# A change to a kernel

A Trainium2 kernel in Tile for eight cores. Each change is traced through the code before it is run; then its result is given, and at the end why.

## The inputs

From the reference program:

~~~python
kernel_name = 'mk_seq_preln_d1_jaxref_r8_29f8b2'
~~~

The reference program's inputs, by name, type and shape, before any split over the cores:

~~~text
L0_attn_x: bfloat16 [32, 256, 128]
L0_attn_in_proj_w: bfloat16 [512, 128]
L0_attn_conv_w: bfloat16 [256, 256, 4]
L0_attn_conv_b: bfloat16 [256]
L0_attn_dt_w: bfloat16 [256, 256]
L0_attn_dt_b: bfloat16 [256]
L0_attn_A_log: bfloat16 [256, 16]
L0_attn_D: bfloat16 [256]
L0_attn_B_w: bfloat16 [16, 256]
L0_attn_C_w: bfloat16 [16, 256]
L0_attn_out_w: bfloat16 [128, 256]
L0_ffn_sg_w: bfloat16 [256, 128]
L0_ffn_su_w: bfloat16 [256, 128]
L0_ffn_sd_w: bfloat16 [128, 256]
L0_ffn_router_w: bfloat16 [8, 128]
L0_ffn_routing_bias: bfloat16 [8]
L0_ffn_wg: bfloat16 [8, 256, 128]
L0_ffn_wu: bfloat16 [8, 256, 128]
L0_ffn_wd: bfloat16 [8, 128, 256]
~~~

## The kernel

This version passes the check below.

~~~python
import contextlib
import concourse.bass as bass
from concourse import mybir
from concourse.masks import make_identity
F32 = mybir.dt.float32
FR = mybir.dt.float32r
BF = mybir.dt.bfloat16
F16 = mybir.dt.float16
ALU = mybir.AluOpType
ACT = mybir.ActivationFunctionType
ENG = mybir.EngineType
PSUM = bass.MemoryType.PSUM
DRAM = bass.MemoryType.DRAM
GB = (1, 2, 1)
B0 = (0, 1, 3)
NG = len(GB)
S = 256
NS = 16
LOOK = 11
def input_shard_spec():
    return {"L0_attn_x": (("core_a", "core_b", "hbm"), None, None)}
def kernel(tc, ins, outs):
    nc = tc.nc
    out = outs[0]
    g_ = lambda n: ins["L0_attn_" + n]
    f_ = lambda n: ins["L0_ffn_" + n]
    x = g_("x")
    st = contextlib.ExitStack()
    with st:
        cp = st.enter_context(tc.tile_pool(name="const", bufs=1))
        wp = st.enter_context(tc.tile_pool(name="work", bufs=3))
        dp = st.enter_context(tc.tile_pool(name="dram", bufs=1, space=DRAM))
        psy = st.enter_context(tc.tile_pool(name="psy", bufs=2, space=PSUM))
        psb = st.enter_context(tc.tile_pool(name="psb", bufs=2, space=PSUM))
        psa = st.enter_context(tc.tile_pool(name="psa", bufs=1, space=PSUM))
        psm = st.enter_context(tc.tile_pool(name="psm", bufs=3, space=PSUM))
        def ps(name="pm", dt=F32, n=512):
            return psm.tile([128, n], dt, name=name, tag="pm")
        xs = [cp.tile([128, GB[g], 2, 128], BF, name=f"xs{g}") for g in range(NG)]
        def load_x(g):
            nc.sync.dma_start(out=xs[g][:].rearrange("k b p d -> k b (p d)"),
                              in_=x[B0[g]:B0[g] + GB[g]].rearrange("b (k p) d -> k b (p d)", p=2))
        cwb = wp.tile([128, 2, 2, 1024], BF, name="cwb", tag="wb", bufs=1)
        cw = cwb[:, 0]
        win = cp.tile([128, 4, 128], BF, name="win")
        dtw = cp.tile([128, 2, 256], BF, name="dtw")
        bcw = cp.tile([16, 2, 256], BF, name="bcw")
        alog = cp.tile([128, 2, NS], BF, name="alog")
        vec = cp.tile([128, 3, 2], BF, name="vec")
        outw = cp.tile([128, 256], BF, name="outw")
        rwn = cp.tile([8, 128], BF, name="rwn")
        rb = cp.tile([128, 8], BF, name="rb")
        wn = cp.tile([128, 3, 9, 256], BF, name="wn", tag="wn")
        cwsrc = g_("conv_w")[:, :, :].rearrange("(o p) i k -> p o (i k)", p=128)
        nc.scalar.dma_start(out=cwb[:, 0, 0], in_=cwsrc[:, 0])
        nc.sync.dma_start(out=cwb[:, 0, 1], in_=cwsrc[:, 1])
        nc.scalar.dma_start(out=win[:], in_=g_("in_proj_w")[:, :].rearrange("(o p) d -> p o d", p=128))
        load_x(0)
        nc.scalar.dma_start(out=dtw[:], in_=g_("dt_w")[:, :].rearrange("(o p) i -> p o i", p=128))
        nc.sync.dma_start(out=bcw[:, 0], in_=g_("B_w")[:, :])
        nc.sync.dma_start(out=bcw[:, 1], in_=g_("C_w")[:, :])
        with nc.allow_non_contiguous_dma(reason="small"):
            for i, n in enumerate(("conv_b", "dt_b", "D")):
                nc.gpsimd.dma_start(out=vec[:, i, :], in_=g_(n)[:].rearrange("(o p) -> p o", p=128))
        nc.sync.dma_start(out=alog[:], in_=g_("A_log")[:, :].rearrange("(o p) n -> p o n", p=128))
        def late_loads():
            for g in range(1, NG):
                load_x(g)
            nc.sync.dma_start(out=outw[:], in_=g_("out_w")[:, :])
            wgn = wn[:, 0].rearrange("p e (o h) -> p e o h", o=2)
            wun = wn[:, 1].rearrange("p e (o h) -> p e o h", o=2)
            wdn = wn[:, 2]
            nc.sync.dma_start(out=rwn[:], in_=f_("router_w")[:, :])
            nc.sync.dma_start(out=rb[:], in_=f_("routing_bias")[:].unsqueeze(0).to_broadcast([128, 8]))
            nc.sync.dma_start(out=wgn[:, 8], in_=f_("sg_w")[:, :].rearrange("(o p) h -> p o h", p=128))
            nc.sync.dma_start(out=wun[:, 8], in_=f_("su_w")[:, :].rearrange("(o p) h -> p o h", p=128))
            nc.sync.dma_start(out=wdn[:, 8], in_=f_("sd_w")[:, :])
            nc.sync.dma_start(out=wgn[:, 0:8], in_=f_("wg")[:, :, :].rearrange("e (o p) h -> p e o h", p=128))
            nc.sync.dma_start(out=wun[:, 0:8], in_=f_("wu")[:, :, :].rearrange("e (o p) h -> p e o h", p=128))
            nc.sync.dma_start(out=wdn[:, 0:8], in_=f_("wd")[:, :, :].rearrange("e h i -> h e i"))
        idf = cp.tile([128, 128], F32, name="idf")
        make_identity(nc, idf[:])
        idb = cp.tile([128, 128], BF, name="idb")
        idh = cp.tile([128, 128], F16, name="idh")
        idr = cp.tile([128, 128], FR, name="idr")
        nc.vector.tensor_copy(idb[:], idf[:])
        nc.vector.tensor_copy(idr[:], idf[:])
        nc.vector.tensor_copy(idh[:], idf[:])
        ones1 = cp.tile([128, 512], BF, name="ones1")
        nc.vector.memset(ones1[:], 1.0)
        eps1 = cp.tile([128, 128], BF, name="eps1")
        nc.vector.memset(eps1[:], 1e-6 / 128)
        nhalf = cp.tile([128, 4], F32, name="nhalf")
        nc.gpsimd.memset(nhalf[:], -0.5)
        xT = [cp.tile([128, GB[g], S + 4], FR, name=f"xT{g}") for g in range(NG)]
        for g in range(NG):
            nc.gpsimd.memset(xT[g][:].bitcast(F32), 0.0)
        vecf = cp.tile([128, 3, 2], F32, name="vecf")
        nc.vector.tensor_copy(vecf[:], vec[:])
        dtb2 = cp.tile([128, 2], F32, name="dtb2")
        nc.vector.tensor_scalar(out=dtb2[:], in0=vecf[:, 1], scalar1=0.5, scalar2=None, op0=ALU.mult)
        A = cp.tile([128, 2, NS], F32, name="A")
        nc.scalar.activation(A[:], alog[:], ACT.Exp)
        nc.vector.tensor_scalar(out=A[:], in0=A[:], scalar1=-1.0, scalar2=None, op0=ALU.mult)
        diagD = cp.tile([128, 2, 128], FR, name="diagD")
        cwT = cwb[:, 1].rearrange("p a (k o) -> p a k o", k=4)
        Wc = cp.tile([128, 4, 256], FR, name="Wc")
        dtwT = cp.tile([128, 2, 256], FR, name="dtwT")
        wzT = cp.tile([128, 256], FR, name="wzT")
        bT = cp.tile([128, 2, 16], FR, name="bT")
        cT = cp.tile([128, 2, 128], FR, name="cT")
        nc.gpsimd.memset(cT[:].bitcast(F32), 0.0)
        def prep_mamba():
            cwv = cw.rearrange("p o (i k) -> p o i k", k=4)
            for it in range(2):
                pt = ps("pt", BF, 1024)
                for o in range(2):
                    for k in range(4):
                        c = (k * 2 + o) * 128
                        nc.tensor.transpose(pt[:, c:c + 128], cwv[:, o, it * 128:(it + 1) * 128, k], idb[:])
                d = cwT[:, it].rearrange("p k o -> p (k o)")
                nc.scalar.copy(out=d[:, 0:512], in_=pt[:, 0:512])
                nc.vector.tensor_copy(d[:, 512:1024], pt[:, 512:1024])
            for kk in range(2):
                pc = ps()
                for k2 in range(2):
                    k = kk * 2 + k2
                    for it in range(2):
                        nc.tensor.matmul(pc[:, k2 * 256:(k2 + 1) * 256], lhsT=win[:, it, :], rhs=cwT[:, it, k, :],
                                         start=(it == 0), stop=(it == 1))
                d = Wc[:, kk * 2:kk * 2 + 2].rearrange("p k o -> p (k o)")
                if kk == 0:
                    nc.scalar.copy(out=d, in_=pc[:])
                else:
                    nc.vector.tensor_copy(d, pc[:])
        def prep_mamba2():
            pt = ps("pt", BF, 1024)
            for it in range(2):
                for o in range(2):
                    c = (it * 2 + o) * 128
                    nc.tensor.transpose(pt[:, c:c + 128], dtw[:, o, it * 128:(it + 1) * 128], idb[:])
            for it in range(2):
                for s in range(2):
                    c = 512 + (it * 2 + s) * 16
                    nc.tensor.transpose(pt[:, c:c + 16], bcw[:, s, it * 128:(it + 1) * 128], idb[0:16, 0:16])
            nc.vector.tensor_copy(dtwT[:].rearrange("p a b -> p (a b)"), pt[:, 0:512])
            bcv = pt[:, 512:576].rearrange("p (a s n) -> p a s n", a=2, s=2)
            nc.scalar.copy(out=bT[:], in_=bcv[:, :, 0, :])
            nc.scalar.copy(out=cT[:, :, 0:16], in_=bcv[:, :, 1, :])
        def prep_z():
            pt = ps("pt", BF, 1024)
            for o in range(2):
                nc.tensor.transpose(pt[:, o * 128:128 + o * 128], win[:, 2 + o, :], idb[:])
            nc.scalar.copy(out=wzT[:], in_=pt[:, 0:256])
            for o in range(2):
                nc.vector.tensor_scalar(out=diagD[:, o, :], in0=idf[:], scalar1=vecf[:, 2, o:o + 1], scalar2=None, op0=ALU.mult)
        wgT = cp.tile([128, 9, 256], BF, name="wgT")
        wuT = cp.tile([128, 9, 256], BF, name="wuT")
        wdT = cp.tile([128, 9, 2, 128], BF, name="wdT")
        outwT = cp.tile([128, 2, 128], FR, name="outwT")
        rwT = cp.tile([128, 8], F32, name="rwT")
        def prep_ffn():
            pt = ps("pt", BF, 1024)
            for it in range(2):
                nc.tensor.transpose(pt[:, it * 128:it * 128 + 128], outw[:, it * 128:it * 128 + 128], idb[:])
            nc.tensor.transpose(pt[:, 256:264], rwn[:], idb[0:8, 0:8])
            nc.scalar.mul(out=outwT[:].rearrange("p a b -> p (a b)"), in_=pt[:, 0:256], mul=0.5)
            nc.scalar.copy(out=rwT[:], in_=pt[:, 256:264])
            yield
            for w_, dst in enumerate((wgT, wuT, wdT)):
                s3 = wn[:, w_].rearrange("p e (o h) -> p (e o) h", o=2)
                d2 = dst[:].rearrange("p e i -> p (e i)") if dst is not wdT else dst[:].rearrange("p e o h -> p (e o h)")
                for c0 in range(0, 18, 6):
                    pt = ps("pt", BF, 1024)
                    for i in range(6):
                        nc.tensor.transpose(pt[:, i * 128:(i + 1) * 128], s3[:, c0 + i, :], idb[:])
                    nc.scalar.copy(out=d2[:, c0 * 128:(c0 + 6) * 128], in_=pt[:, 0:768])
                    yield
        TT = [GB[g] * S for g in range(NG)]
        u = [cp.tile([128, 2, TT[g]], FR, name=f"u{g}") for g in range(NG)]
        dt = [cp.tile([128, 2, TT[g]], F32, name=f"dt{g}") for g in range(NG)]
        sz = [cp.tile([128, 2, TT[g]], F32, name=f"sz{g}") for g in range(NG)]
        dtuT = [cp.tile([128, 2 * GB[g], 256], FR, name=f"dtuT{g}") for g in range(NG)]
        BT = [cp.tile([128, 2 * GB[g], 16], F32, name=f"BT{g}") for g in range(NG)]
        drow = [dp.tile([16, TT[g]], F16, name=f"drow{g}") for g in range(NG)]
        dw = [dp.tile([8, TT[g]], F16, name=f"dw{g}") for g in range(NG)]
        mine = [cp.tile([128, GB[g], 2, 128], BF, name=f"mine{g}") for g in range(NG)]
        Cb = [None] * NG
        ev_all = []
        CQ = 2
        def layernorm(g, src, dst, name):
            nt = 2 * GB[g]
            stt = wp.tile([128, nt, 6], F32, name=f"st{name}", tag="st")
            mv = wp.tile([128, nt, 2], F32, name=f"mv{name}", tag="mv")
            for i in range(nt):
                nc.vector.bn_stats(out=stt[:, i, :], in_=src(i))
            for i in range(nt):
                nc.vector.bn_aggr(out=mv[:, i, :], in_=stt[:, i, :])
            rs = wp.tile([128, nt], F32, name=f"rs{name}", tag="rs")
            nc.vector.tensor_scalar(out=rs[:], in0=mv[:, :, 1], scalar1=1e-5, scalar2=None, op0=ALU.add)
            nc.gpsimd.tensor_tensor(out=rs[:], in0=rs[:], in1=nhalf[:, 0:nt], op=ALU.pow)
            yield
            for i in range(nt):
                nc.vector.tensor_scalar(out=dst[:, i, :], in0=src(i), scalar1=mv[:, i, 0:1], scalar2=rs[:, i:i + 1],
                                        op0=ALU.subtract, op1=ALU.mult)
            yield
        def front_x(g):
            nb, nt = GB[g], 2 * GB[g]
            xl = wp.tile([128, nt, 128], FR, name=f"xl{g}", tag="xl", bufs=1)
            yield from layernorm(g, lambda i: xs[g][:, i // 2, i % 2, :], xl, f"a{g}")
            pt = ps()
            for i in range(nt):
                nc.tensor.matmul(pt[:, i * 128:(i + 1) * 128], lhsT=xl[:, i, :], rhs=idr[:], start=True, stop=True)
            ptv = pt[:, 0:nt * 128].rearrange("d (b p k) -> d b k p", b=nb, p=2)
            nc.scalar.copy(out=xT[g][:, :, 4:S + 4].rearrange("d b (k p) -> d b k p", p=2), in_=ptv)
            yield
        def load_c(g):
            q = len(Cb[g])
            if q < NS // CQ:
                t = wp.tile([128, CQ, TT[g]], F16, name=f"Cb{g}_{q}", tag="Cb", bufs=6)
                nc.sync.dma_start(out=t[:], in_=drow[g][CQ * q:CQ * q + CQ, :].unsqueeze(0).to_broadcast([128, CQ, TT[g]]))
                Cb[g].append(t)
        def front(g):
            nb, nt, T = GB[g], 2 * GB[g], TT[g]
            for o in range(2):
                pu = ps()
                for k in range(4):
                    nc.tensor.matmul(pu[:, 0:T], lhsT=Wc[:, k, o * 128:(o + 1) * 128],
                                     rhs=xT[g][:, :, 1 + k:1 + k + S], start=(k == 0), stop=(k == 3))
                nc.scalar.activation(u[g][:, o, :], pu[:, 0:T], ACT.Identity, bias=vecf[:, 0, o:o + 1])
            yield
            dth = wp.tile([128, 2, T], F32, name=f"dth{g}", tag="t4", bufs=2)
            for o in range(2):
                pd = ps()
                for it in range(2):
                    nc.tensor.matmul(pd[:, 0:T], lhsT=dtwT[:, it, o * 128:(o + 1) * 128], rhs=u[g][:, it, :], start=(it == 0), stop=(it == 1))
                nc.scalar.activation(dth[:, o, :], pd[:, 0:T], ACT.Tanh, scale=0.5, bias=dtb2[:, o:o + 1])
            yield
            pb = ps()
            for i in range(nt):
                for it in range(2):
                    nc.tensor.matmul(pb[:, i * 16:(i + 1) * 16], lhsT=u[g][:, it, i * 128:(i + 1) * 128], rhs=bT[:, it, :],
                                     start=(it == 0), stop=(it == 1))
            nc.scalar.copy(out=BT[g][:].rearrange("p a n -> p (a n)"), in_=pb[:, 0:nt * 16])
            pc = ps()
            for it in range(2):
                nc.tensor.matmul(pc[:, 0:T], lhsT=cT[:, it, :], rhs=u[g][:, it, :], start=(it == 0), stop=(it == 1))
            crow = wp.tile([16, T], F16, name=f"crow{g}", tag="th", bufs=2)
            nc.scalar.copy(out=crow[:], in_=pc[0:16, 0:T])
            nc.sync.dma_start(out=drow[g][:], in_=crow[:])
            Cb[g] = []
            for q in range(2):
                load_c(g)
            yield
            for o in range(2):
                nc.vector.tensor_scalar(out=dth[:, o], in0=dth[:, o], scalar1=0.5, scalar2=0.5, op0=ALU.mult, op1=ALU.add)
                nc.vector.tensor_scalar(out=dt[g][:, o], in0=dth[:, o], scalar1=1e-4, scalar2=1.0, op0=ALU.max, op1=ALU.min)
            dtu = wp.tile([128, 2, T], FR, name=f"dtu{g}", tag="t4", bufs=2)
            for o in range(2):
                nc.vector.tensor_tensor(out=dtu[:, o], in0=dt[g][:, o], in1=u[g][:, o].bitcast(F32), op=ALU.mult)
            for o in range(2):
                nc.vector.memset(dt[g][:, o].rearrange("p (b t) -> p b t", t=S)[:, :, 0:1], 1e30)
            yield
            for h in range(nb):
                pt = ps()
                for i2 in range(2):
                    for o in range(2):
                        c = (i2 * 2 + o) * 128
                        nc.tensor.matmul(pt[:, c:c + 128], lhsT=dtu[:, o, (2 * h + i2) * 128:(2 * h + i2 + 1) * 128], rhs=idr[:],
                                         start=True, stop=True)
                nc.scalar.copy(out=dtuT[g][:, 2 * h:2 * h + 2, :].rearrange("p a d -> p (a d)"), in_=pt[:])
            yield
        def zpath(g):
            T = TT[g]
            for o in range(2):
                pz = ps()
                nc.tensor.matmul(pz[:, 0:T], lhsT=wzT[:, o * 128:(o + 1) * 128], rhs=xT[g][:, :, 4:S + 4], start=True, stop=True)
                th = wp.tile([128, T], F32, name="th", tag="th", bufs=2)
                nc.scalar.activation(th[:], pz[:, 0:T], ACT.Tanh, scale=0.5)
                nc.vector.scalar_tensor_tensor(out=sz[g][:, o, :], in0=th[:], scalar=1.0, in1=pz[:, 0:T], op0=ALU.add, op1=ALU.mult)
            yield
        def units(g):
            return [(g, n, o) for n in range(NS) for o in ((None,) if GB[g] == 1 else (0, 1))]
        allu = [q for g in range(NG) for q in units(g)]
        atile = {}
        def exp_unit(i):
            g, n, o = allu[i]
            t = wp.tile([128, 512], F32, name="a", tag="a", bufs=LOOK + 3)
            if o is None:
                for o2 in range(2):
                    nc.scalar.activation(t[:, o2 * S:(o2 + 1) * S], dt[g][:, o2, :], ACT.Exp, scale=A[:, o2, n:n + 1])
            else:
                nc.scalar.activation(t[:], dt[g][:, o, :], ACT.Exp, scale=A[:, o, n:n + 1])
            atile[i] = t
        diag = {}
        Yt = {}
        def diag_unit(g, n):
            nt = 2 * GB[g]
            t = wp.tile([128, nt, 128], FR, name="diag", tag="diag", bufs=4)
            nc.gpsimd.affine_select(out=t[:], in_=BT[g][:, :, n].unsqueeze(2).to_broadcast([128, nt, 128]), pattern=[[0, nt], [-1, 128]],
                                    compare_op=ALU.is_equal, fill=0.0, base=0, channel_multiplier=1)
            diag[(g, n)] = t
        def start_y(g):
            if GB[g] == 1:
                t = psy.tile([128, 512], F32, name=f"Y{g}", tag="Y")
                Yt[(g, None)] = t
                for o in range(2):
                    nc.tensor.matmul(t[:, o * S:(o + 1) * S], lhsT=diagD[:, o, :], rhs=u[g][:, o, :], start=(o == 0), stop=False,
                                     skip_group_check=True)
            else:
                for o in range(2):
                    t = psy.tile([128, 512], F32, name=f"Y{g}_{o}", tag="Y")
                    Yt[(g, o)] = t
                    nc.tensor.matmul(t[:], lhsT=diagD[:, o, :], rhs=u[g][:, o, :], start=True, stop=False, skip_group_check=True)
        pbt, hct = {}, {}
        DV = lambda i: i % 5 == 4
        def prod_b(i):
            g, n, o = allu[i]
            if (g, n) not in diag:
                diag_unit(g, n)
            dg = diag[(g, n)]
            pb = psb.tile([128, 512], F32, name="pb", tag="pb")
            pbt[i] = pb
            nc.tensor.matmul(pb[:], lhsT=eps1[:], rhs=ones1[:], start=True, stop=False, skip_group_check=True)
            c = 0
            for o2 in ((0, 1) if o is None else (o,)):
                for j in range(2 * GB[g]):
                    nc.tensor.matmul(pb[:, c:c + 128], lhsT=dtuT[g][:, j, o2 * 128:(o2 + 1) * 128], rhs=dg[:, j, :],
                                     start=False, stop=(c == 384), skip_group_check=True)
                    c += 128
        def scan_unit(i):
            g, n, o = allu[i]
            while len(Cb[g]) < min(NS // CQ, n // CQ + 4):
                load_c(g)
            dv = DV(i)
            h = wp.tile([128, 512], F16 if dv else F32, name="h", tag="h")
            nc.vector.tensor_tensor_scan(out=h[:], data0=atile.pop(i)[:], data1=pbt.pop(i)[:], initial=0.0, op0=ALU.mult, op1=ALU.add)
            hC = wp.tile([128, 512], F16 if dv else FR, name="hC", tag="hC", bufs=4)
            cb = Cb[g][n // CQ][:, n % CQ, :]
            eng = nc.vector if dv else nc.gpsimd
            if o is None:
                eng.tensor_tensor(out=hC[:].rearrange("p (o t) -> p o t", o=2), in0=h[:].rearrange("p (o t) -> p o t", o=2),
                                  in1=cb.unsqueeze(1).to_broadcast([128, 2, S]), op=ALU.mult)
            else:
                eng.tensor_tensor(out=hC[:], in0=h[:], in1=cb, op=ALU.mult)
            hct[i] = hC
        def add_y(i):
            g, n, o = allu[i]
            nc.tensor.matmul(Yt[(g, o)][:], lhsT=idh[:] if DV(i) else idr[:], rhs=hct.pop(i)[:], start=False, stop=(n == NS - 1), skip_group_check=True)
        def post(g):
            nb, nt, T = GB[g], 2 * GB[g], TT[g]
            tail = g == NG - 1
            yz = wp.tile([128, 2, nb, 2, 128], FR, name=f"yz{g}", tag="t4", bufs=2)
            for o in range(2):
                src = Yt[(g, None)][:, o * S:(o + 1) * S] if nb == 1 else Yt[(g, o)][:]
                nc.vector.tensor_tensor(out=yz[:, o].rearrange("q b p k -> q b k p"), in0=src.rearrange("q (b k p) -> q b k p", b=nb, p=2),
                                        in1=sz[g][:, o, :].rearrange("q (b k p) -> q b k p", b=nb, p=2), op=ALU.mult)
            yield
            px = ps()
            for i in range(nt):
                for o in range(2):
                    nc.tensor.matmul(px[:, i * 128:(i + 1) * 128], lhsT=yz[:, o, i // 2, i % 2, :], rhs=outwT[:, o, :],
                                     start=(o == 0), stop=(o == 1))
            x1 = wp.tile([128, nt, 128], F32, name=f"x1_{g}", tag="x1", bufs=2)
            nc.vector.tensor_tensor(out=x1[:].rearrange("k i d -> k (i d)"), in0=px[:, 0:nt * 128],
                                    in1=xs[g][:].rearrange("k b p d -> k (b p d)"), op=ALU.add)
            xt = wp.tile([128, nt, 128], F32, name=f"xt{g}", tag="xt", bufs=1)
            yield
            yield from layernorm(g, lambda i: x1[:, i, :], xt, f"b{g}")
            pt = ps()
            for i in range(nt):
                nc.tensor.transpose(pt[:, i * 128:(i + 1) * 128], xt[:, i, :], idf[:])
            xtF = wp.tile([128, T], F32, name=f"xtF{g}", tag="xtF", bufs=1)
            nc.vector.tensor_copy(xtF[:], pt[:, 0:T])
            xtT = wp.tile([128, T], F16, name=f"xtT{g}", tag="xtT", bufs=2)
            nc.scalar.copy(out=xtT[:], in_=pt[:, 0:T])
            pr = ps()
            for i in range(nt):
                nc.tensor.matmul(pr[:, i * 8:(i + 1) * 8], lhsT=xtF[:, i * 128:(i + 1) * 128], rhs=rwT[:], start=True, stop=True)
            lg = wp.tile([128, nt, 8], F32, name=f"lg{g}", tag="lg")
            nc.vector.tensor_tensor(out=lg[:], in0=pr[:, 0:nt * 8].rearrange("p (a b) -> p a b", b=8), in1=rb[:].unsqueeze(1).to_broadcast([128, nt, 8]), op=ALU.add)
            pp = wp.tile([128, nt, 8], F32, name=f"pp{g}", tag="pp")
            nc.scalar.activation(pp[:], lg[:], ACT.Tanh, scale=0.5)
            yield
            nc.vector.tensor_scalar(out=pp[:], in0=pp[:], scalar1=0.5, scalar2=0.5, op0=ALU.mult, op1=ALU.add)
            m8 = wp.tile([128, nt, 8], F32, name=f"m8{g}", tag="m8")
            for i in range(nt):
                nc.vector.max(out=m8[:, i, :], in_=pp[:, i, :])
            ssum = wp.tile([128, nt], F32, name=f"ssum{g}", tag="ssum")
            nc.vector.tensor_tensor(out=ssum[:], in0=m8[:, :, 0], in1=m8[:, :, 1], op=ALU.add)
            nc.vector.memset(m8[:, :, 2:8], -1.0)
            rep = wp.tile([128, nt, 8], F32, name=f"rep{g}", tag="rep")
            for i in range(nt):
                nc.vector.match_replace(out=rep[:, i, :], in_to_replace=m8[:, i, :], in_values=pp[:, i, :], imm_value=0.0)
            rsum = wp.tile([128, nt], F32, name=f"rsum{g}", tag="rsum")
            nc.vector.reciprocal(rsum[:], ssum[:])
            nc.vector.tensor_tensor(out=pp[:], in0=pp[:], in1=rep[:], op=ALU.subtract)
            wv = wp.tile([128, nt, 8], F16, name=f"wv{g}", tag="wv")
            nc.vector.tensor_tensor(out=wv[:], in0=pp[:], in1=rsum[:].unsqueeze(2).to_broadcast([128, nt, 8]), op=ALU.mult)
            yield
            xw = {}
            if not tail:
                pw = ps("pw", F16, 1024)
                for i in range(nt):
                    nc.tensor.transpose(pw[0:8, i * 128:(i + 1) * 128], wv[:, i, :], idh[:])
                wrow = wp.tile([8, T], F16, name=f"wrow{g}", tag="wrow", bufs=1)
                nc.scalar.copy(out=wrow[:], in_=pw[0:8, 0:T])
                nc.sync.dma_start(out=dw[g][:], in_=wrow[:])
                wb = wp.tile([128, 8, T], F16, name=f"wb{g}", tag="wb", bufs=1)
                for q in range(2):
                    nc.sync.dma_start(out=wb[:, 4 * q:4 * q + 4, :], in_=dw[g][4 * q:4 * q + 4, :].unsqueeze(0).to_broadcast([128, 4, T]))
            def scale(e):
                t = wp.tile([128, T], F16, name=f"xw{g}", tag="xw")
                if tail:
                    pw = ps()
                    for i in range(nt):
                        nc.tensor.matmul(pw[:, i * 128:(i + 1) * 128], lhsT=wv[:, i, e:e + 1].to_broadcast([128, 128]), rhs=idh[:], start=True, stop=True)
                    nc.vector.tensor_tensor(out=t[:], in0=xtT[:], in1=pw[:, 0:T], op=ALU.mult)
                else:
                    nc.gpsimd.tensor_tensor(out=t[:], in0=xtT[:], in1=wb[:, e, :], op=ALU.mult)
                xw[e] = t
            acc = psa.tile([128, nt, 128], F32, name=f"acc{g}", tag="acc")
            order = [8] + list(range(8))
            fu = [(e, (0, 1)) for e in order] if nb == 1 else [(e, (it,)) for e in order for it in range(2)]
            pgu, hht, sgu = {}, {}, {}
            def up(q):
                e, its = fu[q]
                if e < 8 and e not in xw:
                    scale(e)
                pg = ps()
                pu = ps()
                rhs_u = xtT[:] if e == 8 else xw[e][:]
                for c, it in enumerate(its):
                    nc.tensor.matmul(pg[:, c * T:(c + 1) * T], lhsT=wgT[:, e, it * 128:(it + 1) * 128], rhs=xtT[:], start=True, stop=True)
                for c, it in enumerate(its):
                    nc.tensor.matmul(pu[:, c * T:(c + 1) * T], lhsT=wuT[:, e, it * 128:(it + 1) * 128], rhs=rhs_u, start=True, stop=True)
                sg = wp.tile([128, 512], F16, name="sg", tag="sg")
                nc.scalar.activation(sg[:], pg[:], ACT.Silu)
                if tail and q % 2 == 0:
                    sgu[q] = (sg, pu)
                else:
                    us = wp.tile([128, 512], F16, name="us", tag="us")
                    nc.scalar.copy(out=us[:], in_=pu[:])
                    sgu[q] = (sg, us)
            def mul(q):
                hh = wp.tile([128, 512], F16, name="hh", tag="hh")
                a_, b_ = sgu.pop(q)
                nc.vector.tensor_tensor(out=hh[:], in0=a_[:], in1=b_[:], op=ALU.mult)
                hht[q] = hh
            def down(q):
                e, its = fu[q]
                hh = hht.pop(q)
                for c, it in enumerate(its):
                    for i in range(nt):
                        nc.tensor.matmul(acc[:, i, :], lhsT=hh[:, c * T + i * 128:c * T + (i + 1) * 128], rhs=wdT[:, e, it, :],
                                         start=(q == 0 and c == 0 and i == 0), stop=(q == len(fu) - 1 and it == 1), skip_group_check=True)
            for q in range(len(fu) + 2):
                if q + 1 < len(fu) and fu[q + 1][0] < 8 and fu[q + 1][0] not in xw:
                    scale(fu[q + 1][0])
                if q < len(fu):
                    up(q)
                if 0 <= q - 1 < len(fu):
                    mul(q - 1)
                if q >= 2:
                    down(q - 2)
                yield
            nc.vector.tensor_tensor(out=mine[g][:].rearrange("k b p d -> k (b p) d"), in0=acc[:], in1=x1[:], op=ALU.add)
            if not ev_all:
                ev_all.append(cp.tile([128, 8 * 4 * 256], BF, name="every", tag="wn"))
            every = ev_all[0][:, 2048 * B0[g]:2048 * (B0[g] + nb)].rearrange("k (r b f) -> k r b f", r=8, b=nb)
            mv_ = mine[g][:].rearrange("k b p d -> k (b p d)")
            ev = every.rearrange("k r b f -> k r (b f)")
            with tc.collective(replica_groups=[list(range(8))], shared_outs=[ev], sems=1) as cc:
                (recv,) = cc.sems
                inc = cc.remote_dma_broadcast_einops(ev, mv_, remote_sem=recv, repeat="R p f -> S p R f")
                cc.wait_inc(recv, inc, acquire=[ev])
            ov = out[:, :, :].rearrange("(r b) (k p) d -> k r b (p d)", b=4, p=2)
            for b in range(nb):
                if tail:
                    for hf in range(2):
                        (nc.sync if hf else nc.scalar).dma_start(out=ov[:, 4 * hf:4 * hf + 4, B0[g] + b, :], in_=every[:, 4 * hf:4 * hf + 4, b, :])
                else:
                    nc.sync.dma_start(out=ov[:, :, B0[g] + b, :], in_=every[:, :, b, :])
            yield
        def drain(gen):
            for _ in gen:
                pass
        with tc.manual_schedule(engines={ENG.Activation, ENG.SP}):
            prep_mamba()
            drain(front_x(0))
            prep_mamba2()
            drain(front(0))
            prep_z()
            late_loads()
            issued = 0
            done_front = 1
            def background():
                drain(zpath(0))
                yield
                for g in range(1, NG):
                    yield from front_x(g)
                    yield from front(g)
                    yield ("front", g)
                    yield from zpath(g)
                    if g == 1:
                        yield from prep_ffn()
            bg = [background()]
            ready = [units(0).__len__()]
            lim = [len(units(0))]
            nxt = [0]
            def step_bg():
                while bg:
                    try:
                        r = next(bg[0])
                        if isinstance(r, tuple):
                            lim[0] += len(units(r[1]))
                        return True
                    except StopIteration:
                        bg.pop(0)
                return False
            def pump(upto):
                while nxt[0] < min(upto, lim[0]):
                    exp_unit(nxt[0])
                    nxt[0] += 1
            def ensure(k):
                while lim[0] <= k and step_bg():
                    pass
                pump(k + 1)
            NU = len(allu)
            i = 0
            pump(4)
            prod_b(0)
            prod_b(1)
            for g in range(NG):
                start_y(g)
                for k in range(len(units(g))):
                    pump(i + LOOK)
                    ensure(i)
                    scan_unit(i)
                    if i + 2 < NU:
                        ensure(i + 2)
                        prod_b(i + 2)
                    if i + 4 < NU and allu[i + 4][0] == g and allu[i + 4][:2] not in diag:
                        diag_unit(*allu[i + 4][:2])
                    if k >= 1:
                        add_y(i - 1)
                    i += 1
                    step_bg()
                add_y(i - 1)
                bg.append(post(g))
            while step_bg():
                pass
~~~

## The check

Each version is built for the chip and then run in the instruction-level simulator with its race detector on. The run must end, and the outputs must be finite and agree with the reference within bounds. A version can fail by a data race, a semaphore race, a deadlock, NaN or inf, wrong values, a read of memory that it has not written, or a refusal by the build. The simulator fills memory that was never written with NaN and refuses most reads of bytes that still belong to an earlier tile. Tile gives a tile its slot at its first write; tiles of one tag take their slots in the order in which the code first writes them, while other ready work may be reordered; a deadlock over slots is found when the kernel is built.

## Change 1, to the kernel above

~~~diff
--- before.py
+++ after.py
@@ -485,7 +485,7 @@
         def drain(gen):
             for _ in gen:
                 pass
-        with tc.manual_schedule(engines={ENG.Activation, ENG.SP}):
+        with tc.manual_schedule(engines={ENG.Activation, ENG.SP, ENG.DVE, ENG.Pool, ENG.PE}):
             prep_mamba()
             drain(front_x(0))
             prep_mamba2()
@@ -531,8 +531,8 @@
             pump(4)
             prod_b(0)
             prod_b(1)
+            start_y(0)
             for g in range(NG):
-                start_y(g)
                 for k in range(len(units(g))):
                     pump(i + LOOK)
                     ensure(i)
@@ -540,13 +540,18 @@
                     if i + 2 < NU:
                         ensure(i + 2)
                         prod_b(i + 2)
-                    if i + 4 < NU and allu[i + 4][0] == g and allu[i + 4][:2] not in diag:
+                    if i + 4 < NU and lim[0] > i + 4 and allu[i + 4][:2] not in diag:
                         diag_unit(*allu[i + 4][:2])
-                    if k >= 1:
+                    if g > 0 and k == 1:
+                        p = post(g - 1)
+                        next(p)
+                        bg.append(p)
+                        start_y(g)
+                    if i >= 1:
                         add_y(i - 1)
                     i += 1
                     step_bg()
-                add_y(i - 1)
-                bg.append(post(g))
+            add_y(i - 1)
+            bg.append(post(NG - 1))
             while step_bg():
                 pass
~~~

### Trace

1. The diff, hunk by hunk.
 - `manual_schedule(engines=...)` gains DVE, Pool and PE, so all five engines keep code order. This touches every slot tag.
 - `start_y(0)` moves before the loop and the per-group `start_y(g)` leaves the loop head. This touches the `psy` tag `Y` (2 slots).
 - The guard of `diag_unit` drops the same-group test and adds `lim[0] > i + 4`. This touches tag `diag` (4 slots) and reads of `BT[g]`.
 - At `g > 0 and k == 1`, `p = post(g - 1); next(p); bg.append(p); start_y(g)`. This touches `Y`, `sz` and tag `t4` (2 slots).
 - `add_y` is guarded by `i >= 1` instead of `k >= 1`; the last `add_y` and the last `post` move behind both loops.

2. The first hunk sets the test for deadlock. Tile's dependencies point backwards in code order, so a cycle can only come from a slot: a tile's first write must not need the release of a tile whose last reader stands later in the code on a queue that the write holds up. Several tags are examined that way below.

3. Trip counts come first. `background()` yields after `zpath(0)` (1), `front_x(1)` (2 to 4), `front(1)` (5 to 9), `("front", 1)` (10), `zpath(1)` (11), `prep_ffn` (12 to 21), `front_x(2)` (22 to 24), `front(2)` (25 to 29), `("front", 2)` (30), `zpath(2)` (31). One `step_bg()` ends each trip, so call c is made at i = c-1. `lim[0]` goes from 16 to 48 at i=9 and to 64 at i=29. `ensure(16)` first comes at i=14 and `ensure(48)` at i=46, so neither adds a step.

4. Does every unit reach its own Y? At i=0 `add_y` is skipped. At i=1 to 15 it adds units 0 to 14 to `Yt[(0, None)]`. At i=16 (g=1, k=0) it adds unit 15, with `stop` true. At i=17 `next(p)` runs post(0) up to its first yield, after unit 15; then `start_y(1)` is issued, and only then `add_y(16)` uses `Yt[(1, 0)]`. At i=48 unit 47 closes group 1; at i=49 post(1) begins and `start_y(2)` precedes `add_y(48)`. After the loops i=64, and `add_y(63)` precedes `post(2)`. Every unit is added once, after its opening matmul.

5. Tag `Y`: Y0 takes one slot, Y1_0 the other, and Y1_1 needs Y0 released. Y0's last reader is the multiply into `yz`, `in0=src.rearrange(...)`, in the first segment of post(0), which `next(p)` emits before `start_y(1)`. Y2 likewise follows both multiplies of post(1). No later reader exists.

6. Does that early segment read something not written yet? It reads `sz[g]`. `zpath(0)` is call 1 and `zpath(1)` is call 11; post(0) begins at i=17 and post(1) at i=49. `sz[2]` comes at call 31, before `post(2)`. All are written first.

7. Tag `t4` holds `dth`, `dtu` and `yz` in two slots, and `yz0` now comes in the middle of `background`. At i=17, 17 calls are done, so `background` stands inside `prep_ffn`; `dth1` and `dtu1` had their last readers by call 9. `yz0` therefore gets a slot. It is read only by the `px` matmuls in post(0)'s second segment, and `bg.append(p)` puts that behind the rest of `background`, at call 32.

8. So `yz0` is live throughout `front(2)`. Could `dth2` and `dtu2` starve? `dth2` (call 26) takes the other slot. Its last reader is `tensor_scalar(out=dt[g][:, o], in0=dth[:, o], ...)`, which stands before the first write of `dtu2`, `tensor_tensor(out=dtu[:, o], ...)`, in the same segment. With slots drawn from a free pool, `dtu2` takes the slot that `dth2` gave back. A strict rotation would instead hand it `yz0`'s slot: `px` stands on PE after the `dtuT` matmuls that need `dtu2`, and the build would deadlock. Allocation is from the free pool, so one slot suffices; this remains the narrowest place.

9. At i=49, call 48 has given post(0)'s eighteenth yield and call 49 popped it. `yz0` is gone, `front(2)` is over, and `yz1` has a slot. `yz2` comes after post(1) is exhausted.

10. Tag `pm` (3 slots): only one generator runs at a time, and the early segment makes no `pm` tile. Front, prep and post segments consume theirs before yielding, except the tail: `sgu[q] = (sg, pu)` holds `pu` for even q until `mul(q)` in the next trip. There `scale` makes and consumes `pw`, then `pg` and `pu` of q+1 follow: at most three live. The DVE multiply of `mul(q)` needs nothing from `up(q+1)`, so its order closes no cycle.

11. Tags `pb` and `a`: `prod_b(i + 2)` follows `scan_unit(i)`, so two `pb` slots suffice, with `prod_b(0)` and `prod_b(1)` filling them at the start. `pump(i + 11)` leaves 11 live `a` tiles in 14 slots. `hC` is consumed one trip later, in 4 slots.

12. Tag `diag`: at i=12 `allu[16]` is (1, 0) and 48 > 16, so it is made early. `BT[1]` was written in call 7, before `lim` rose. The older tiles not yet used then number one, unit 15's. At i=44 `allu[48]` is (2, 0), with `lim` 64. Every tile four places back has had its `prod_b`.

13. Tag `Cb` (6 slots): at i=6 `front(1)` adds two tiles to group 0's four live ones, q=3 to 6. At i=8 q=7 needs q=3 back, last read at i=7. At i=26 `front(2)` adds two to group 1's q=2 to 5; q=6 at i=28 follows q=2's last read at i=27. All in order.

14. Single-slot tags: `wb` goes from `cwb` (last read in `prep_mamba`) to `wb0`, then `wb1` after post(0) ended. `acc` is read into `mine` before the next post. `every` follows `wn`, whose readers end at call 21. `xl`, `xt` and `xtF` are consumed within one generator at a time.

15. Could Pool order hang the collectives? Each core runs the same order: its send is in the code before `cc.wait_inc`, and groups 0, 1 and 2 come in the same sequence everywhere. No core's send stands behind a wait that needs a later send. Which engine the helper uses is not printed.

16. PSUM accumulation: as the Trainium skill's PSUM page states, `first_mm` clears the bits of a bank. Y0 keeps one start for its bank and Y1 tiles have their own banks, and the new order puts no second start into an open Y. Matmuls write PSUM in issue order. The engine names match the machine's engines, and no operand changed.

17. Weighing: no forward slot dependency was found. The riskiest new access is `yz0` held across `front(2)`; it closes because the last `dth[:, o]` read precedes the first `dtu[:, o]` write, given free-pool slots. The forecast is a pass, with a build deadlock as the remaining risk.

Verdict before the run: it passes the check (chance of passing: 77 in 100).

### Result

The version passed the check.

## Why change 1 passed

A near version deadlocked:

~~~text
concourse.bass_interp.DeadlockException: Deadlock detected!
Tile Y1_1_788 (needed by I-789, InstMatmult from kernel.py::314) is waiting for a slot of tag 'Y' of pool 'psy' (bufs=2); all of that tag's slots are held by Y0_365, Y1_0_786.
If the tiles on a line above must be live at the same time, raise bufs= for their tag or give some of them another tag.
Core 0, ins I-803, InstMatmult from kernel.py::324 deadlocked waiting for instruction I-789, InstMatmult from kernel.py::314 to start in instruction I-803
Core 0, ins I-804, InstMatmult from kernel.py::328 deadlocked waiting for instruction I-803, InstMatmult from kernel.py::324 to start in instruction I-804
[cut]
~~~

From that version to this one:

~~~diff
--- before.py
+++ after.py
@@ -532,6 +532,6 @@
             prod_b(0)
             prod_b(1)
+            start_y(0)
             for g in range(NG):
-                start_y(g)
                 for k in range(len(units(g))):
                     pump(i + LOOK)
@@ -541,12 +541,17 @@
                         ensure(i + 2)
                         prod_b(i + 2)
-                    if i + 4 < NU and allu[i + 4][0] == g and allu[i + 4][:2] not in diag:
+                    if i + 4 < NU and lim[0] > i + 4 and allu[i + 4][:2] not in diag:
                         diag_unit(*allu[i + 4][:2])
-                    if k >= 1:
+                    if g > 0 and k == 1:
+                        p = post(g - 1)
+                        next(p)
+                        bg.append(p)
+                        start_y(g)
+                    if i >= 1:
                         add_y(i - 1)
                     i += 1
                     step_bg()
-                add_y(i - 1)
-                bg.append(post(g))
+            add_y(i - 1)
+            bg.append(post(NG - 1))
             while step_bg():
                 pass
~~~

With DVE, Pool and PE also kept in code order, a tile's first write must not wait for a release that its own queue holds up. Tag "Y" is the tightest case: `psy` has `bufs=2`, Y0 takes one slot, Y1_0 the other, and Y1_1 needs Y0 back. Y0's last reader is the `yz` multiply that opens `post(0)`.

The near version has the same engine set but runs `start_y(g)` at the loop head and only appends `post(g)` behind `background`. By the trip counts, `post(0)` then first runs at call 32 (i=31), while the Y1_1 matmul stands on PE at i=16, ahead of `prod_b(18)`. Scan 18 needs that product and stands on DVE ahead of `yz`, which closes the cycle. The message names the first link: "all of that tag's slots are held by Y0_365, Y1_0_786". I-803 and I-804, waiting behind I-789, are likely the two matmuls of `prod_b`.

Here `next(p)` at k=1 emits the multiply after `add_y(15)` and before `start_y(g)`; i=17 adds unit 16 only afterwards. The rule, from the message and the code: where the queues keep code order, the last reader of a full tag must precede the next first write in the code if it stands on a queue that the write holds up.

On a chip. No chip run of this version is shown, and a pass in the simulator leaves that open.

The trace in hindsight. Step 5 decided it: the early segment "`next(p)` emits before `start_y(1)`" is exactly what the near version lacks. Step 4 supplies the order of the adds. 

Step 8 called `t4` "the narrowest place"; the build's success settles that `dtu2` does not have to wait for the slot of `yz0`. Step 15 rested on an unprinted helper. The settled fact closes most of it: `cc.wait_inc` by default executes nothing and holds no engine; later accesses to `ev` wait for the count.

To carry over. When more engines are put in manual code order, check each full slot tag: the last reader of the tile to be freed, if it stands on a queue that the next tile's first write holds up, must be emitted before that write, not left in a generator that runs trips later.
